# A change to a kernel

A Trainium2 kernel in raw Bass. Each change is traced through the code before it is run; then its result is given, and at the end why.

## The inputs

From the reference program:

~~~python
kernel_name = 'mk_hybrid_d1_jaxref_r8_84e0f1'
~~~

The reference program's inputs, by name, type and shape:

~~~text
L0_attn_a_u: float32 [1, 2048, 128]
L0_attn_a_D: float32 [128]
L0_attn_a_Lambda_re: float32 [64]
L0_attn_a_Lambda_im: float32 [64]
L0_attn_a_log_dt: float32 [128]
L0_attn_a_W_re: float32 [128, 64]
L0_attn_a_W_im: float32 [128, 64]
L0_attn_b_in_proj_w: float32 [384, 128]
L0_attn_b_in_proj_b: float32 [384]
L0_attn_b_out_proj_w: float32 [128, 128]
L0_attn_b_out_proj_b: float32 [128]
L0_ffn_Wqkv: float32 [6, 128, 3072]
L0_ffn_q_scale: float32 [6, 64]
L0_ffn_k_scale: float32 [6, 64]
L0_ffn_Wo: float32 [6, 1024, 128]
L0_ffn_ln_g: float32 [6, 128]
L0_ffn_ln_b: float32 [6, 128]
L0_ffn_W1: float32 [6, 128, 682]
L0_ffn_b1: float32 [6, 682]
L0_ffn_W2: float32 [6, 341, 128]
L0_ffn_b2: float32 [6, 128]
~~~

## The kernel

This version passes the check below. Parts that the changes do not touch are left out, as marked.

~~~python
import numpy as np
import concourse.bass as bass
from concourse import mybir
from contextlib import ExitStack
F32 = mybir.dt.float32
BF16 = mybir.dt.bfloat16
I32 = mybir.dt.int32
ALU = mybir.AluOpType
ACT = mybir.ActivationFunctionType
AX = mybir.AxisListType
P = 128
SEQ = 2048
TILES = SEQ // P
# ... lines 14 to 17 left out
DH = 64
WIN = 32
INNER = HEADS * DH
# ... lines 21 to 24 left out
PAIR = 2 * P
# ... lines 26 to 51 left out
    def phase_ends(self, but=()):
# ... lines 53 to 95 left out
def norm_phase(nc, g, name, split, ahead=None):
    with ExitStack() as c:
# ... lines 98 to 117 left out
        def _(pe):
# ... lines 119 to 124 left out
            def widen(b):
                pe.wait_ge(s_rs, b + 1)
                for t in range(4):
                    mm = nc.tensor.matmul(ps[:, b, t * P:t * P + P], rs[:, b, t:t + 1].to_broadcast([P, P]),
# ... lines 129 to 153 left out
        def _(dve):
            if split:
                nc.vector.memset(g.za[HALF:P, 0:1], 0.0)
            def centre(b):
                dve.wait_ge(s_mean, b + 1)
                nc.vector.tensor_tensor(xc[:, b, :], g.x[:, CH * b:CH * b + CH], ps[:, b, :],
                                        ALU.subtract).then_inc(s_xc, 1)
# ... lines 161 to 163 left out
            def scale(b):
                dve.wait_ge(s_wide, b + 1)
                if split:
                    for h in range(2):
                        rows = slice(h * HALF, h * HALF + HALF)
                        nc.vector.tensor_tensor(own(g.za, h, CH * b, CH), xc[rows, b, :], ps[rows, b, :], ALU.mult)
                else:
                    nc.vector.tensor_tensor(g.za[:, CH * b:CH * b + CH], xc[:, b, :], ps[:, b, :], ALU.mult)
            for b in range(3):
                centre(b)
            invert(0)
            centre(3)
# ... lines 176 to 182 left out
        g.sem.phase_ends(but=kept)
class Stack:
    CONSTS = 16 * 8
    def __init__(self, nc, g, c, name):
# ... lines 187 to 193 left out
        self.rope = sb("rope", [P, TILES, 4, DH])
        self.qks = sb("qks", [P, DEPTH, 4, DH])
        self.b1c = sb("b1c", [P, DEPTH, 2, NCH])
        self.b2c = sb("b2c", [P, DEPTH])
        self.lng = sb("lng", [P, DEPTH])
        self.lnb = sb("lnb", [P, DEPTH])
# ... lines 200 to 205 left out
        self.consts, self.rope_in = g.sem("f_consts"), g.sem("f_rope_in")
# ... lines 207 to 218 left out
    def load(self, sp):
        d = self.g.d
        rope = d["rope"].rearrange("p (t f d) -> p t f d", t=TILES, f=4)
        n = 0
        for dst, src in ((self.rope[:, 0:4, :, :], rope[:, 0:4, :, :]),
                         (self.qks[:, :, :, :], d["qk_scale"].partition_broadcast(P)),
                         (self.mask[:, :, :], d["mask"].rearrange("p (a b) -> p a b", a=2)),
                         (self.carry_w[:, :], d["carry"]),
                         (self.b2c[:, :], d["b2"]), (self.lng[:, :], d["ln_g"]), (self.lnb[:, :], d["ln_b"]),
# ... lines 228 to 233 left out
        sp.dma_start(self.rope[:, 4:TILES, :, :], rope[:, 4:TILES, :, :]).then_inc(self.rope_in, 16)
# ... lines 235 to 240 left out
def stack_phase(nc, g, name, st, out=None):
    with ExitStack() as c:
# ... lines 243 to 246 left out
        w_qkv, w_o, w_1, w_2, rope, qks = st.w_qkv, st.w_o, st.w_1, st.w_2, st.rope, st.qks
        b1c, b2c, lng, lnb, mask, carry_w = st.b1c, st.b2c, st.lng, st.lnb, st.mask, st.carry_w
        qT, kT, aT, vA = st.qT, st.kT, st.aT, st.vA
        consts, rope_in, qkv_in, o_in, ff_in = st.consts, st.rope_in, st.qkv_in, st.o_in, st.ff_in
        xst = sb("xst", [P, 2, P])
        tab = sb("tab", [P, 2, 4, DH])
        sq = sb("sq", [P, 2, INNER])
        rot1 = sb("rot1", [P, 2, INNER])
        rot2 = sb("rot2", [P, 2, INNER])
# ... lines 256 to 267 left out
        xc = sb("xc", [P, PAIR])
        xq = sb("xq", [P, PAIR])
        xd = sb("xd", [P, 2])
        xr = sb("xr", [P, 2])
        xm = sb("xm", [P, PAIR])
        xn = sb("xn", [P, PAIR])
        gel = sb("gel", [P, NCH, PAIR])
        hT = sb("hT", [P, NCH, PAIR])
# ... lines 276 to 278 left out
        s_mm, oA_mm, o_mm, y_mm = sem("s_mm"), sem("oA_mm"), sem("o_mm"), sem("y_mm")
        q_sq, k_sq, v_sb = sem("q_sq"), sem("k_sq"), sem("v_sb")
        qT_sb, kT_sb, aT_sb, oT_sb = sem("qT_sb"), sem("kT_sb"), sem("aT_sb"), sem("oT_sb")
        exp_done = sem("exp_done")
        x_in = [sem("x_in0"), sem("x_in1")]
        q_rot, k_rot = sem("q_rot"), sem("k_rot")
# ... lines 285 to 288 left out
        tab_done, carry_done, q_add, k_add, a_done = (sem("tab_done"), sem("carry_done"), sem("q_add"),
# ... lines 290 to 294 left out
        xr_done, xr_mm, xm_done, xn_done = sem("xr_done"), sem("xr_mm"), sem("xm_done"), sem("xn_done")
        gel_done, h_done, za_done = sem("gel_done"), sem("h_done"), sem("za_done")
        block_end = c.enter_context(ExitStack())
        block = block_end.enter_context(nc.Block())
        def wait(eng, sm, value):
            if not isinstance(value, int) or value > 0:
                eng.wait_ge(sm, value)
        x_sum, out_stored = sem("x_sum"), sem("out_stored")
        CONSTS = st.CONSTS
        def walk(eng, pair, apart=False):
            on, off = (True, True), (False, False)
            every = dict(S1=True, S2=on, S3=on, S4=on, FS=True, FP=True)
            start = [dict(every, S2=(False, True), S3=off, S4=off, FS=False, FP=False),
                     dict(every, S4=(False, True), FS=False, FP=False),
                     dict(every, FP=False)]
            for L in range(DEPTH):
                for p in range(4):
                    pair(L=L, p=p, G=L * PAIRS + p, **(start[p] if L == 0 and p < 3 else every))
                with eng.Fori(4, PAIRS - 1 if apart else PAIRS) as p:
                    pair(L=L, p=p, G=L * PAIRS + p, **every)
                if apart:
                    pair(L=L, p=PAIRS - 1, G=L * PAIRS + PAIRS - 1, **every)
            pair(L=DEPTH, p=0, G=DEPTH * PAIRS, S1=False, S2=(True, False), S3=on, S4=on, FS=True, FP=True)
            pair(L=DEPTH, p=1, G=DEPTH * PAIRS + 1, S1=False, S2=off, S3=off, S4=(True, False), FS=True, FP=True)
            pair(L=DEPTH, p=2, G=DEPTH * PAIRS + 2, S1=False, S2=off, S3=off, S4=off, FS=False, FP=True)
        def layer_o(L, p, e):
            return L - 1 if isinstance(p, int) and 2 * p + e < 3 else L
        def heads(ap):
            return ap.rearrange("p (h d) -> p h d", d=DH)
        def each_head(ap):
            return ap.rearrange("p (h a) -> p h a", a=1).to_broadcast([P, HEADS, DH])
        def back(L, p, n):
            if isinstance(p, int) and p < n:
                return L - 1, PAIRS + p - n
            return L, p - n
        @block.sync
        def _(sp):
            g.sem.clear_earlier(sp)
            def load_x(p, e):
                sp.dma_start(xst[:, e, :], shifted(g.za, p * PAIR + e * P, P)).then_inc(x_in[e], 16)
            load_x(0, 0)
            load_x(0, 1)
            def pair(L, p, G, S1, S2, S3, S4, FS, FP):
                if not S1:
                    return
                for e in range(2):
                    T = G * 2 + e
                    sp.wait_ge(v_sb, T + 1)
                    if isinstance(p, int) and p == PAIRS - 1:
                        if L + 1 < DEPTH:
                            load_x(0, e)
                    else:
                        load_x(p + 1, e)
                    if e == 1 and S3[e]:
                        sp.wait_ge(oT_sb, T - 1)
                    sp.dma_start(vB[WIN:P, e, :], vA[0:P - WIN, e, :]).then_inc(vB_dma, 16)
                    sp.dma_start(vB[0:WIN, e, :], vA[P - WIN:P, 1 - e, :]).then_inc(vB_dma, 16)
                if isinstance(p, int) and L + 1 < DEPTH:
                    if p == 1:
                        wait(sp, v_mm, L * TILES)
                        st.load_qkv(sp, L + 1)
                    if p == 2:
                        wait(sp, y_mm, L * TILES)
                        st.load_o(sp, L + 1)
                    if p == 3:
                        wait(sp, y2_mm, L * PAIRS)
                        st.load_ff(sp, L + 1)
            walk(sp, pair, apart=True)
            sp.wait_ge(vB_dma, 32 * DEPTH * TILES)
            for e in range(2):
                sp.wait_ge(x_in[e], 16 * DEPTH * PAIRS)
            sp.wait_ge(qkv_in, 16 * DEPTH)
            sp.wait_ge(o_in, 16 * DEPTH)
            sp.wait_ge(ff_in, 48 * DEPTH)
            if out is not None:
                for b in range(4):
                    sp.wait_ge(x_sum, b + 1)
                    sp.dma_start(out[:, b * CH:b * CH + CH], g.x[:, b * CH:b * CH + CH]).then_inc(out_stored, 16)
                sp.wait_ge(out_stored, 64)
        @block.tensor
        def _(pe):
            pe.wait_ge(consts, CONSTS)
            def pair(L, p, G, S1, S2, S3, S4, FS, FP):
                for e in range(2):
                    tile_step(L, p, G, e, S1, S2[e], S3[e], S4[e], FS, FP)
            def tile_step(L, p, G, e, S1, S2, S3, S4, FS, FP):
                T = G * 2 + e
                first = isinstance(p, int) and p == 0 and e == 1
                Lf = back(L, p, 3)[0]
                pz = back(L, p, 2)[1]
                def query_product():
                    if isinstance(p, int) and p == 0 and e == 0:
                        pe.wait_ge(qkv_in, 16 * (L + 1))
                    pe.wait_ge(x_in[e], 16 * G + 16)
                    wait(pe, v_sb, T)
                    for j in range(2):
                        mm = nc.tensor.matmul(ps[3][:, j * CH:j * CH + CH], xst[:, e, :],
                                              w_qkv[:, L % 2, j * CH:j * CH + CH], start=True, stop=True)
                    mm.then_inc(q_mm, 1)
                def query_transposes():
                    pe.wait_ge(q_n, T)
                    wait(pe, sub_done, T - 1)
                    for j in range(HP):
                        mm = nc.tensor.transpose(ps[0][:, j * P:j * P + P], qn[:, 1 - e, j * P:j * P + P],
                                                 g.ident[:, :])
                    mm.then_inc(qT_mm, 1)
                def spread_roots():
                    pe.wait_ge(xr_done, G - 2)
                    if S4:
                        pe.wait_ge(oT_sb, T - 2)
                    for t in range(2):
                        mm = nc.tensor.matmul(ps[2][:, CH + t * P:CH + t * P + P],
                                              xr[:, t:t + 1].to_broadcast([P, P]), g.ident[:, :],
                                              start=True, stop=True, skip_group_check=True)
                    mm.then_inc(xr_mm, 1)
                def key_product():
                    if e == 0:
                        if FS:
                            wait(pe, xd_done, G - 2)
                        if FP:
                            wait(pe, za_done, G - 3)
                    else:
                        if FS:
                            wait(pe, xc_done, G - 1)
                        if FP:
# ... lines 420 to 432 left out
                def projection():
                    Lo = layer_o(L, p, e)
                    if isinstance(p, int) and p == 1 and e == 1:
                        pe.wait_ge(o_in, 16 * (Lo + 1))
                    pe.wait_ge(oT_sb, T - 2)
                    if FP and e == 1:
# ... lines 439 to 443 left out
                def scores():
                    pe.wait_ge(kT_sb, T)
                    pe.wait_ge(carry_done, T)
                    for b in range(2):
# ... lines 448 to 454 left out
                        nc.tensor.matmul(out, pick, m.to_broadcast([r.stop - r.start, 4, P]),
# ... lines 456 to 467 left out
                def weight_transposes():
                    pe.wait_ge(a_done, T - 1)
                    if S4:
                        pe.wait_ge(zb_done, T - 2)
                    if FP and e == 0:
# ... lines 473 to 477 left out
                def keys_read():
                    if S1:
                        pe.wait_ge(k_sq, T + 1)
                        pe.wait_ge(k_rot, T + 1)
                    elif e == 0:
                        pe.wait_ge(za_done, G - 3)
                def token_means():
# ... lines 485 to 488 left out
                    nc.tensor.matmul(ps[1][:, 0:PAIR], g.mean_w[:, :], shifted(g.zb, pz * PAIR, PAIR),
                                     start=True, stop=True).then_inc(mean_mm, 1)
                def token_variances():
                    keys_read()
                    pe.wait_ge(xq_done, G - 1)
                    if FP and not S1:
# ... lines 495 to 499 left out
                def second_product():
                    keys_read()
                    pe.wait_ge(h_done, G - 2)
                    for j, (f0, fn) in enumerate(FCH):
                        mm = nc.tensor.matmul(ps[1][:, CH:CH + PAIR], w_2[0:fn, Lf % 2, j, :], hT[0:fn, j, :],
                                              start=(j == 0), stop=(j == NCH - 1))
                    mm.then_inc(y2_mm, 1)
                def value_product():
                    pe.wait_ge(q_sq, T + 1)
                    pe.wait_ge(q_rot, T + 1)
# ... lines 510 to 514 left out
                def attend():
                    pe.wait_ge(aT_sb, T - 1)
                    for u, through in ((1, oA_mm), (0, o_mm)):
# ... lines 518 to 520 left out
                        for hp in range(HP):
                            for h2 in range(2):
                                h = 2 * hp + h2
                                out = ps[2][64 * h2:64 * h2 + 64, hp * P:hp * P + P]
                                mm = nc.tensor.matmul(
                                    out.rearrange("p (a b i) -> p a b i", a=2, b=2)[:, :, u, :],
                                    v[:, e, h * DH:h * DH + DH],
# ... lines 528 to 530 left out
                def first_product():
                    pe.wait_ge(xn_done, G - 2)
                    if isinstance(p, int) and p == 3:
                        pe.wait_ge(ff_in, 48 * (Lf + 1))
                    if FS:
# ... lines 536 to 538 left out
                    for j, (f0, fn) in enumerate(FCH):
                        mm = nc.tensor.matmul(ps[1][0:fn, j * PAIR:(j + 1) * PAIR], w_1[:, Lf % 2, f0:f0 + fn],
                                              xn[:, :], start=True, stop=True, skip_group_check=True)
                    mm.then_inc(ha_mm, 1)
                    if S3:
                        pe.wait_ge(oT_sb, T - 1)
                    else:
                        pe.wait_ge(gel_done, G - 3)
                        if S4:
                            pe.wait_ge(zb_done, T - 2)
                    for j, (f0, fn) in enumerate(FCH):
                        mm = nc.tensor.matmul(ps[2][0:fn, j * PAIR:j * PAIR + PAIR],
                                              w_1[:, Lf % 2, FF + f0:FF + f0 + fn],
                                              xn[:, :], start=True, stop=True, skip_group_check=True)
# ... lines 553 to 555 left out
                if S2:
                    query_transposes()
                if e == 0:
                    if FP:
# ... lines 560 to 562 left out
                    if S2:
                        key_transposes()
                    if S4:
                        projection()
                    if S2:
                        scores()
                    if S3:
                        weight_transposes()
                    if FS:
# ... lines 572 to 574 left out
                    if S3:
                        attend()
                    if FP:
                        first_product()
                else:
                    if S4:
# ... lines 581 to 583 left out
                    if S2:
# ... lines 585 to 587 left out
                    if S3:
                        weight_transposes()
                    if S2:
                        scores()
                    if FS:
                        token_variances()
                    if S3:
                        attend()
                    if FP:
# ... lines 597 to 599 left out
        def _(act):
            act.wait_ge(consts, CONSTS)
            def pair(L, p, G, S1, S2, S3, S4, FS, FP):
                for e in range(2):
                    tile_step(L, p, G, e, S1, S2[e], S3[e], FS, FP)
            def tile_step(L, p, G, e, S1, S2, S3, FS, FP):
                T = G * 2 + e
                Lf = back(L, p, 3)[0]
# ... lines 608 to 616 left out
                def query_squares():
                    act.wait_ge(q_rot, T + 1)
                    wait(act, q_n2, T)
                    nc.scalar.activation(sq[:, 0, :], ps[3][:, :], ACT.Square).then_inc(q_sq, 1)
                def keys_out():
                    act.wait_ge(kT_mm, T)
                    wait(act, carry_done, T - 1)
                    nc.scalar.activation(kT[:, 1 - e, :, WIN:WIN + P],
                                         ps[0][:, :].rearrange("p (a c) -> p a c", c=P), ACT.Copy).then_inc(kT_sb, 1)
                def key_squares():
                    act.wait_ge(k_rot, T + 1)
                    wait(act, k_n2, T)
                    nc.scalar.activation(sq[:, 1, :], ps[1][:, :], ACT.Square).then_inc(k_sq, 1)
                def weights_out():
                    act.wait_ge(aT_mm, T - 1)
                    wait(act, o_mm, T - 2)
                    for wg in range(2):
                        r = slice(64 * wg, 64 * wg + 64)
                        last = nc.scalar.activation(
                            aT[r, :, :, :, wg, :].rearrange("p a b c d -> p (a b c) d"),
                            ps[2][r, :].rearrange("p (a c) -> p a c", c=WIN), ACT.Copy)
                    last.then_inc(aT_sb, 1)
                def centred_squares():
                    act.wait_ge(xc_done, G - 1)
                    wait(act, var_mm, G - 2)
                    nc.scalar.activation(xq[:, :], xc[:, :], ACT.Square).then_inc(xq_done, 1)
                def norm_roots():
                    act.wait_ge(n_max, T + 1)
                    nc.scalar.activation(nd[:, :], nx[:, :], ACT.Sqrt).then_inc(n_dev, 1)
                def deviations():
                    act.wait_ge(var_mm, G - 1)
                    wait(act, xr_done, G - 2)
                    nc.scalar.activation(xd[:, :], ps[1][:, 0:2], ACT.Sqrt, bias=g.eps[:, 0:1]
                                         ).then_inc(xd_done, 1)
                def output_out():
                    act.wait_ge(o_mm, T - 1)
                    wait(act, y_mm, T - 2)
                    nc.scalar.activation(oT[:, :, :].rearrange("p a b -> p (a b)"), ps[2][:, :], ACT.Copy
                                         ).then_inc(oT_sb, 1)
                def values_out():
                    act.wait_ge(v_mm, T + 1)
                    wait(act, oA_mm, T - 1)
                    wait(act, vB_dma, 32 * T)
                    nc.scalar.activation(vA[:, e, :], ps[3][:, :], ACT.Copy).then_inc(v_sb, 1)
                def gates():
                    act.wait_ge(hg_mm, G - 2)
                    wait(act, h_done, G - 3)
                    for j, (f0, fn) in enumerate(FCH):
                        last = nc.scalar.activation(gel[0:fn, j, :], ps[2][0:fn, j * PAIR:j * PAIR + PAIR], ACT.Gelu,
                                                    bias=b1c[0:fn, Lf, 1, j:j + 1])
                    last.then_inc(gel_done, 1)
                def exponentials():
                    act.wait_ge(sub_done, T)
# ... lines 670 to 704 stand in the diff
            dve.wait_ge(consts, CONSTS)
# ... lines 706 to 716 stand in the diff
                nc.vector.tensor_tensor(rot2[:, x, :].rearrange("p (h a d) -> p h a d", a=2, d=half), swapped,
                                        sin.to_broadcast([P, HEADS, 2, half]), ALU.mult).then_inc(done, 1)
            def tile_step(L, p, G, e, S1, S2, S3, S4, FS, FP):
# ... lines 720 to 737 stand in the diff
                    wait(dve, y2_mm, G - 3)
                    for j, (f0, fn) in enumerate(FCH):
                        last = nc.vector.scalar_tensor_tensor(hT[0:fn, j, :],
                                                              ps[1][0:fn, j * PAIR:(j + 1) * PAIR],
                                                              b1c[0:fn, Lf, 0, j:j + 1], gel[0:fn, j, :],
                                                              ALU.add, ALU.mult)
                    last.then_inc(h_done, 1)
# ... lines 745 to 757 stand in the diff
                    for h in range(2):
                        last = nc.vector.tensor_tensor(own(g.zb, h, pt * PAIR + (1 - e) * P, P),
                                                       own(g.za, h, pt * PAIR + (1 - e) * P, P),
                                                       ps[2][h * HALF:h * HALF + HALF, 0:P], ALU.add)
                    last.then_inc(zb_done, 1)
                def norms():
                    dve.wait_ge(q_sq, T + 1)
                    nc.vector.tensor_reduce(n2[:, 0:HEADS], heads(sq[:, 0, :]), AX.X, ALU.add).then_inc(q_n2, 1)
                    dve.wait_ge(k_sq, T + 1)
                    nc.vector.tensor_reduce(n2[:, HEADS:2 * HEADS], heads(sq[:, 1, :]), AX.X, ALU.add
                                            ).then_inc(k_n2, 1)
                    dve.wait_ge(k_n2, T + 1)
                    nc.vector.tensor_scalar(nx[:, :], n2[:, :], 1e-24, None, ALU.max).then_inc(n_max, 1)
                def centre():
                    dve.wait_ge(mean_mm, G - 1)
                    wait(dve, xm_done, G - 2)
                    nc.vector.tensor_tensor(xc[:, :], shifted(g.zb, pz * PAIR, PAIR), ps[1][:, 0:PAIR],
                                            ALU.subtract).then_inc(xc_done, 1)
                def maxima():
                    dve.wait_ge(s_mm, T)
                    nc.vector.tensor_reduce(smax[:, :], heads(ps[0][:, :]), AX.X, ALU.max).then_inc(max_done, 1)
                def inverse_norms():
                    dve.wait_ge(n_dev, T + 1)
                    nc.vector.reciprocal(ny[:, :], nd[:, :]).then_inc(n_inv, 1)
                def subtract_maxima():
                    dve.wait_ge(max_done, T)
                    wait(dve, aT_mm, T - 2)
                    nc.vector.tensor_tensor(heads(prob[:, 1 - e, :]), heads(ps[0][:, :]), each_head(smax[:, :]),
                                            ALU.subtract).then_inc(sub_done, 1)
                def scale_queries():
                    dve.wait_ge(n_inv, T + 1)
                    wait(dve, qT_mm, T - 1)
                    dve.wait_ge(q_add, T + 1)
                    nc.vector.tensor_tensor(heads(qn[:, e, :]), heads(rot1[:, 0, :]), each_head(ny[:, 0:HEADS]),
                                            ALU.mult).then_inc(q_n, 1)
                def inverse_deviations():
                    dve.wait_ge(xd_done, G - 1)
                    wait(dve, xr_mm, G - 2)
                    nc.vector.reciprocal(xr[:, :], xd[:, :]).then_inc(xr_done, 1)
                def add_feed_forward():
                    dve.wait_ge(y2_mm, G - 2)
                    for h in range(2):
                        r = slice(h * HALF, h * HALF + HALF)
                        last = nc.vector.scalar_tensor_tensor(own(g.za, h, pf * PAIR, PAIR), ps[1][r, CH:CH + PAIR],
# ... lines 802 to 843 stand in the diff
                pair(L=L, p=p, **on)
                if L == DEPTH:
                    for b in ((0, 1, 2), (), (3,))[p]:
                        wait(dve, za_done, (DEPTH - 1) * PAIRS + 2 * b + 2)
                        for h in range(2):
                            r = slice(h * HALF, h * HALF + HALF)
                            cols = slice(b * CH, b * CH + CH)
                            last = nc.vector.tensor_tensor(g.x[r, cols], g.x[r, cols], own(g.za, h, b * CH, CH),
                                                           ALU.add)
                        last.then_inc(x_sum, 1)
            walk(dve, lambda **on: sums(pair, **on))
        @block.gpsimd
        def _(pool):
            pool.wait_ge(consts, CONSTS)
            def pair(L, p, G, S1, S2, S3, S4, FS, FP):
                for e in range(2):
# ... lines 860 to 872 stand in the diff
                    wait(pool, k_rot, T - 1)
                    nc.gpsimd.tensor_tensor(kT[:, 1 - e, :, 0:WIN], kT[:, e, :, P:P + WIN],
# ... lines 875 to 887 stand in the diff
                    pool.wait_ge(k_add, T + 1)
                    wait(pool, kT_mm, T - 1)
                    nc.gpsimd.tensor_tensor(heads(kn[:, e, :]), heads(rot1[:, 1, :]),
                                            each_head(ny[:, HEADS:2 * HEADS]), ALU.mult).then_inc(k_n, 1)
            walk(pool, pair)
        block_end.close()
        g.sem.phase_ends()
def col(buf, index, stride, off, n=1):
    names = "abcd"[:len(buf.shape) - 1]
    flat = buf[tuple([slice(None)] * len(buf.shape))]
    if len(names) > 1:
        flat = flat.rearrange("p %s -> p (%s)" % (" ".join(names), " ".join(names)))
    return flat[:, bass.ds(index * stride + off, n)]
def conv_phase(nc, g):
    with ExitStack() as c:
        def sb(n, shape, dt=F32):
            return c.enter_context(nc.sbuf_tensor("cv_" + n, shape, dt))
        def sem(n):
            return g.sem("cv_" + n)
        prm = sb("prm", [P, 2 * NS])
        lam = sb("lam", [P, 2 * NS])
        cold = sb("cold", [P, 2])
        steps = sb("steps", [P, 2, 8, NS])
        dt_ = sb("dt", [P, 1])
        elr = sb("elr", [P, NS])
        ab = sb("ab", [P, 2, NS])
        ea = sb("ea", [P, 2, 8, NS])
        th = sb("th", [P, 2, 8, NS])
        turns = sb("turns", [P, 2, 2 * 8 * NS])
        ang = sb("ang", [P, 2, 2 * 8 * NS])
        sc = sb("sc", [P, 2, 2 * 8 * NS])
        mag = sb("mag", [P, 2 * 8 * NS])
        z = sb("z", [P, 2, 2, 8, NS])
        u = sb("u", [P, 4, 8, NS])
        uw = sb("uw", [P, 2, 8, NS])
        prod = sb("prod", [P, 8, 8 * NS])
        prod2 = sb("prod2", [P, 8, 8 * NS])
        taps = sb("taps", [P, LK])
        pad = sb("pad", [P, P])
        toep = sb("toep", [P, BLK, 3, 4, BLK])
        ut = sb("ut", [P, NBLK + 2, BLK])
        y = sb("y", [P, NBLK, BLK])
        yT = sb("yT", [P, SEQ])
        ps = c.enter_context(nc.psum_tensor("cv_ps", [P, 4, CH], F32))
        kd = nc.dram_tensor("taps_scratch", [P, P], F32, kind="Internal").ap()
        loaded, exps, chain = sem("loaded"), sem("exps"), sem("chain")
        args_done, trig_done, pad_done = sem("args_done"), sem("trig_done"), sem("pad_done")
        pad_stored, toep_zero, toep_in = sem("pad_stored"), sem("toep_zero"), sem("toep_in")
        ut_done, conv_mm, y_done = sem("ut_done"), sem("conv_mm"), sem("y_done")
# ... lines 937 to 973 left out
        def _(dve):
# ... lines 975 to 985 left out
            link(v.tensor_scalar(ab[:, 0, :], elr[:, :], dt_[:, 0:1], -1.0, ALU.mult, ALU.mult))
            link(v.tensor_scalar(ab[:, 1, :], lam[:, NS:2 * NS], dt_[:, 0:1], None, ALU.mult))
            st = steps[:, :, :, :].rearrange("p a b n -> p (a b) n")
            for part, dst in ((0, ea), (1, th)):
                v.tensor_tensor(dst[:, :, :, :].rearrange("p a b n -> p (a b) n"), st,
                                ab[:, part:part + 1, :].to_broadcast([P, 16, NS]), ALU.mult).then_inc(args_done, 1)
            dve.wait_ge(args_done, 2)
            t_ = th[:, :, :, :].rearrange("p a b n -> p (a b n)")
            for k, quarter in ((0, 0.0), (1, 0.25)):
                link(v.tensor_scalar(turns[:, k, :], t_, 1.0 / TWO_PI, quarter, ALU.mult, ALU.add))
            link(v.tensor_scalar(turns[:, :, :], turns[:, :, :], ROUND, None, ALU.add))
            link(v.tensor_scalar(turns[:, :, :], turns[:, :, :], -ROUND, None, ALU.add))
            for k in range(2):
                link(v.scalar_tensor_tensor(ang[:, k, :], turns[:, k, :], -TURN_HI, t_, ALU.mult, ALU.add))
            link(v.scalar_tensor_tensor(ang[:, :, :], turns[:, :, :], -TURN_LO, ang[:, :, :], ALU.mult, ALU.add))
            link(v.tensor_scalar(ang[:, 1, :], ang[:, 1, :], TWO_PI / 4, None, ALU.add))
            v.tensor_scalar(ang[:, :, :], ang[:, :, :], SIN_MAX, -SIN_MAX, ALU.min, ALU.max).then_inc(args_done, 1)
            dve.wait_ge(trig_done, 1)
            link(v.tensor_tensor(z[:, :, :, :, :].rearrange("p s a b n -> p s (a b n)"), sc[:, :, :],
                                 mag[:, :].rearrange("p (o n) -> p o n", o=1).to_broadcast([P, 2, 2 * 8 * NS]),
                                 ALU.mult))
            wre = prm[:, 0:NS].rearrange("p (o n) -> p o n", o=1).to_broadcast([P, 8, NS])
            wim = prm[:, NS:2 * NS].rearrange("p (o n) -> p o n", o=1).to_broadcast([P, 8, NS])
            for k, (w, s) in enumerate(((wre, 1), (wim, 0), (wre, 0), (wim, 1))):
                link(v.tensor_tensor(u[:, k, :, :], z[:, s, 1, :, :], w, ALU.mult))
            link(v.tensor_tensor(uw[:, 0, :, :], u[:, 0, :, :], u[:, 1, :, :], ALU.subtract))
            link(v.tensor_tensor(uw[:, 1, :, :], u[:, 2, :, :], u[:, 3, :, :], ALU.add))
            for k, dst in ((0, prod), (1, prod2)):
                for a in range(8):
                    ins = v.tensor_tensor(dst[:, a, :].rearrange("p (b n) -> p b n", b=8),
                                          z[:, 1 - k, 0, :, :],
                                          uw[:, k, a:a + 1, :].to_broadcast([P, 8, NS]), ALU.mult)
# ... lines 1018 to 1020 left out
            link(v.tensor_reduce(taps[:, :].rearrange("p (a b) -> p a b", a=8),
                                 prod[:, :, :].rearrange("p a (b n) -> p a b n", b=8), AX.X, ALU.add))
            link(v.tensor_copy(pad[:, BLK - 1:BLK - 1 + LK], taps[:, :]))
            v.tensor_tensor(pad[:, BLK - 1:BLK], taps[:, 0:1], cold[:, 1:2], ALU.add).then_inc(pad_done, 1)
            dve.wait_ge(y_done, 4)
            link(v.transpose(yT[:, :], y[:, :, :].rearrange("p a b -> p (a b)")))
            v.tensor_tensor(g.x[:, :], g.x[:, :], yT[:, :], ALU.add)
# ... lines 1028 to 1082 left out
def causal_phase(nc, g, st):
# ... lines 1084 to 1107 left out
        through = 0 if r < 0 else h * PER_HEAD + sum(JT - x for x in range(j + 1))
# ... lines 1109 to 1134 left out
    with ExitStack() as c:
# ... lines 1136 to 1236 left out
        def _(pe):
# ... lines 1238 to 1250 left out
            def score(u):
# ... lines 1252 to 1254 left out
                slot = 2 * (u % 2)
# ... lines 1256 to 1258 left out
                for c0 in range(0, cols, CH):
                    w = min(CH, cols - c0)
                    diag = hf * 2 * CH + c0 + w == (i + 1) * P
                    mm = nc.tensor.matmul(ps[:, slot + c0 // CH, 0:w], qs[:, b, pos[i]:pos[i] + P],
                                          ks[:, b, hf * 2 * CH + c0:hf * 2 * CH + c0 + w],
                                          start=True, stop=not diag, skip_group_check=True)
                    if diag:
                        mm = nc.tensor.matmul(ps[:, slot + c0 // CH, w - P:w], g.identb[:, :], masks[:, 0, :],
# ... lines 1267 to 1338 left out
        def _(dve):
            v = nc.vector
            dve.wait_ge(loaded, st.LOADS)
            for x in range(2):
                for b in range(4):
# ... lines 1344 to 1350 left out
                    v.tensor_scalar(dst, src, bcol[:, x:x + 1],
                                    float(BD) ** -0.5 if x == 0 else 1.0, ALU.add, ALU.mult).then_inc(full_done, 1)
# ... lines 1353 to 1366 left out
            for b in range(4):
                for t in range(4):
                    last = v.tensor_tensor(va[:, 4 * b + t, :, 0:BD],
                                           ps[:, b, t * P:t * P + P].rearrange("p (h d) -> p h d", h=BH),
                                           bv[:, :].rearrange("p (h d) -> p h d", h=BH), ALU.add)
            last.then_inc(v_done, 1)
            def reduce(u):
# ... lines 1374 to 1376 left out
                slot = 2 * (u % 2)
# ... lines 1378 to 1380 left out
                v.tensor_reduce(mpart[:, head % 2, hf, col_:col_ + 1],
                                ps[:, slot:slot + 2, :].rearrange("p a b -> p (a b)")[:, 0:cols], AX.X, ALU.max
# ... lines 1383 to 1388 left out
            def split_max(head):
# ... lines 1390 to 1393 left out
                v.tensor_scalar(nm[:, :], ps[0:JT, bank, 0:P], -1.0, None, ALU.mult).then_inc(m_split, 1)
# ... lines 1395 to 1425 left out
            def divide(b):
                s = slice(b * CH, b * CH + CH)
                dve.wait_ge(wide_mm, b + 1)
                v.tensor_tensor(ctxn[:, s], ctx[:, s], ps[:, b, :], ALU.mult).then_inc(ctx_done, 1)
            def add_out(b):
                dve.wait_ge(y_mm, b + 1)
                for odd in range(2):
# ... lines 1433 to 1435 left out
                    v.scalar_tensor_tensor(xv, yv, bcol[:, 2:3], xv, ALU.add, ALU.add)
# ... lines 1437 to 1489 left out
def constants():
    bfloat16 = mybir.dt.np(BF16)
    half = np.arange(0, DH, 2, dtype=np.float32)
    inv_freq = (1.0 / np.float32(10000.0) ** (half / np.float32(DH))).astype(np.float32)
    t = np.arange(SEQ, dtype=np.float32)
    freqs = (t[:, None] * inv_freq[None, :]).astype(np.float32).astype(np.float64)
    base = (half.astype(np.float64) + 0.4 * DH) / (1.4 * DH)
# ... lines 1497 to 1502 left out
    rope = np.stack(tabs, 1).reshape(TILES, P, 4 * DH).transpose(1, 0, 2).reshape(P, -1).astype(np.float32)
# ... lines 1504 to 1510 left out
    return {
        "rope": rope, "carry": carry,
# ... lines 1513 to 1527 left out
def layout(inputs):
# ... lines 1529 to 1538 left out
    half = DH // 2
# ... lines 1540 to 1563 left out
~~~

## The check

Each version is built for the chip and then run in the instruction-level simulator with its race detector on. The run must end, and the outputs must be finite and agree with the reference within bounds. A version can fail by a data race, a semaphore race, a deadlock, NaN or inf, wrong values, a read of memory that it has not written, or a refusal by the build. The simulator fills memory that was never written with NaN and refuses most reads of bytes that still belong to an earlier tile. The race detector takes semaphore waits and drains, with what follows from them, as order. Queue order serves between TensorE's matmuls and transposes, except in the row-tile case below; on another engine it does not order a compute instruction's write after an earlier compute instruction's read, whatever the distance. It also counts as data races, when nothing orders them, two engines on one PSUM bank and 32-partition quadrant, reads included; two matmuls from different row tiles of one tiling mode into one bank and quadrant; and two Pool instructions in which different Q7 cores both read or both write the same 16 partitions, the cores being counted from each operand's start partition. A wait on an engine's compute instruction covers its earlier compute instructions. Most reads of SBUF or PSUM bytes last written under another tensor's name are refused, padding included.

## Change 1, to the kernel above

~~~diff
--- before.py
+++ after.py
@@ -670,35 +670,43 @@
                     nc.scalar.activation(prob[:, 1 - e, :], prob[:, 1 - e, :], ACT.Exp).then_inc(exp_done, 1)
                 if S2:
                     queries_out()
-                if S1:
-                    query_squares()
-                if S2:
-                    keys_out()
-                if S1:
-                    key_squares()
-                if S3:
-                    weights_out()
                 if e == 0:
-                    if FS:
-                        centred_squares()
-                    if S1:
-                        norm_roots()
+                    if S2:
+                        keys_out()
+                    if S1:
+                        query_squares()
+                        key_squares()
                     if S3:
-                        output_out()
-                    if S1:
-                        values_out()
-                    if FP:
-                        gates()
-                else:
+                        weights_out()
                     if S1:
                         norm_roots()
                         values_out()
                     if S3:
                         output_out()
+                    if S2:
+                        exponentials()
+                    if FP:
+                        gates()
+                    if FS:
+                        centred_squares()
+                else:
+                    if S1:
+                        query_squares()
+                    if S2:
+                        keys_out()
+                    if S1:
+                        key_squares()
+                    if S3:
+                        weights_out()
+                    if S1:
+                        norm_roots()
+                        values_out()
                     if FS:
                         deviations()
-                if S2:
-                    exponentials()
+                    if S2:
+                        exponentials()
+                    if S3:
+                        output_out()
             walk(act, pair)
         @block.vector
         def _(dve):
@@ -706,11 +714,12 @@
             def pair(L, p, G, S1, S2, S3, S4, FS, FP):
                 for e in range(2):
                     tile_step(L, p, G, e, S1, S2[e], S3[e], S4[e], FS, FP)
-            def rotate(x, slot, T, e, done):
+            def turn_cos(x, slot, e):
                 src = ps[slot][:, :].rearrange("p (h d) -> p h d", d=DH)
                 cos = tab[:, e, 2 * x, :].rearrange("p (a d) -> p a d", a=1)
                 nc.vector.tensor_tensor(rot1[:, x, :].rearrange("p (h d) -> p h d", d=DH), src,
                                         cos.to_broadcast([P, HEADS, DH]), ALU.mult)
+            def turn_sin(x, slot, e, done):
                 half = DH // 2
                 swapped = ps[slot][:, :].rearrange("p (h a d) -> p h a d", a=2, d=half)[:, :, ::-1, :]
                 sin = tab[:, e, 2 * x + 1, :].rearrange("p (o a d) -> p o a d", o=1, a=2)
@@ -720,18 +729,22 @@
                 T = G * 2 + e
                 Lf, pf = back(L, p, 3)
                 pz = back(L, p, 2)[1]
-                def rotate_queries():
+                def queries_cos():
                     dve.wait_ge(q_mm, T + 1)
                     dve.wait_ge(tab_done, T + 1)
                     wait(dve, q_n, T)
-                    rotate(0, 3, T, e, q_rot)
+                    turn_cos(0, 3, e)
+                def queries_sin():
+                    turn_sin(0, 3, e, q_rot)
                 def normalise():
                     dve.wait_ge(xr_mm, G - 2)
                     nc.vector.tensor_tensor(xm[:, :], xc[:, :], ps[2][:, CH:CH + PAIR], ALU.mult).then_inc(xm_done, 1)
+                def gain():
                     dve.wait_ge(xm_done, G - 2)
                     wait(dve, hg_mm, G - 3)
-                    nc.vector.tensor_scalar(xn[:, :], xm[:, :], lng[:, Lf:Lf + 1], lnb[:, Lf:Lf + 1],
-                                            ALU.mult, ALU.add).then_inc(xn_done, 1)
+                    nc.vector.scalar_tensor_tensor(xn[:, :], xm[:, :], lng[:, Lf:Lf + 1],
+                                                   lnb[:, Lf:Lf + 1].to_broadcast([P, PAIR]), ALU.mult, ALU.add
+                                                   ).then_inc(xn_done, 1)
                 def gate():
                     dve.wait_ge(ha_mm, G - 2)
                     dve.wait_ge(gel_done, G - 2)
@@ -745,13 +758,16 @@
                 def denominators():
                     dve.wait_ge(exp_done, T - 1)
                     nc.vector.tensor_reduce(ssum[:, :], heads(prob[:, e, :]), AX.X, ALU.add).then_inc(sum_done, 1)
+                def inverse_denominators():
                     dve.wait_ge(sum_done, T - 1)
                     wait(dve, a_done, T - 2)
                     nc.vector.reciprocal(sinv[:, :], ssum[:, :]).then_inc(inv_done, 1)
-                def rotate_keys():
+                def keys_cos():
                     dve.wait_ge(k_mm, T + 1)
                     wait(dve, k_n, T)
-                    rotate(1, 1, T, e, k_rot)
+                    turn_cos(1, 1, e)
+                def keys_sin():
+                    turn_sin(1, 1, e, k_rot)
                 def add_attention():
                     pt = back(L, p, 2 - e)[1]
                     dve.wait_ge(y_mm, T - 2)
@@ -802,42 +818,59 @@
                                                               b2c[r, Lf:Lf + 1],
                                                               own(g.zb, h, pf * PAIR, PAIR), ALU.add, ALU.add)
                     last.then_inc(za_done, 1)
-                if S1:
-                    rotate_queries()
                 if e == 0:
+                    if S3:
+                        denominators()
+                        inverse_denominators()
+                    if S1:
+                        queries_cos()
+                        keys_cos()
                     if FP:
                         normalise()
+                    if S1:
+                        queries_sin()
+                        keys_sin()
+                    if S4:
+                        add_attention()
+                    if S1:
+                        norms()
+                    if FP:
+                        gain()
+                    if S2:
+                        maxima()
+                    if FS:
+                        centre()
+                    if S2:
+                        subtract_maxima()
+                    if S1:
+                        inverse_norms()
+                        scale_queries()
+                else:
                     if S3:
                         denominators()
                     if S1:
-                        rotate_keys()
+                        queries_cos()
+                    if FP:
+                        gate()
+                    if S1:
+                        queries_sin()
+                    if S3:
+                        inverse_denominators()
                     if S4:
                         add_attention()
                     if S1:
+                        keys_cos()
+                        keys_sin()
                         norms()
-                    if FS:
-                        centre()
-                else:
-                    if FP:
-                        gate()
-                    if S3:
-                        denominators()
-                    if S4:
-                        add_attention()
-                    if S1:
-                        rotate_keys()
-                        norms()
-                if S2:
-                    maxima()
-                if S1:
-                    inverse_norms()
-                if S2:
-                    subtract_maxima()
-                if S1:
-                    scale_queries()
-                if e == 1:
+                    if S2:
+                        maxima()
+                        subtract_maxima()
+                    if S1:
+                        inverse_norms()
                     if FS:
                         inverse_deviations()
+                    if S1:
+                        scale_queries()
                     if FP:
                         add_feed_forward()
             def sums(pair, L, p, **on):
@@ -860,13 +893,6 @@
                     tile_step(L, p, G, e, S1, S2[e], S3[e])
             def tile_step(L, p, G, e, S1, S2, S3):
                 T = G * 2 + e
-                if S1:
-                    if L == 0 and isinstance(p, int) and p == 2 and e == 0:
-                        pool.wait_ge(rope_in, 16)
-                    nc.gpsimd.tensor_tensor(
-                        tab[:, e, :, :].rearrange("p f d -> p (f d)"),
-                        col(rope, p * 2 + e, 4 * DH, 0, 4 * DH), col(qks, L, 4 * DH, 0, 4 * DH),
-                        ALU.mult).then_inc(tab_done, 1)
                 if S2:
                     wait(pool, kT_sb, T - 1)
                     wait(pool, s_mm, T - 2)
@@ -875,13 +901,19 @@
                                             carry_w[:, :].rearrange("p (a b) -> p a b", b=1).to_broadcast(
                                                 [P, HP, WIN]), ALU.mult).then_inc(carry_done, 1)
                 if S1:
-                    pool.wait_ge(q_rot, T + 1)
-                    nc.gpsimd.tensor_tensor(rot1[:, 0, :], rot1[:, 0, :], rot2[:, 0, :], ALU.add).then_inc(q_add, 1)
+                    if L == 0 and isinstance(p, int) and p == 2 and e == 0:
+                        pool.wait_ge(rope_in, 16)
+                    nc.gpsimd.tensor_tensor(
+                        tab[:, e, :, :].rearrange("p f d -> p (f d)"),
+                        col(rope, p * 2 + e, 4 * DH, 0, 4 * DH), col(qks, L, 4 * DH, 0, 4 * DH),
+                        ALU.mult).then_inc(tab_done, 1)
                 if S3:
                     pool.wait_ge(inv_done, T - 1)
                     nc.gpsimd.tensor_tensor(heads(prob[:, e, :]), heads(prob[:, e, :]), each_head(sinv[:, :]),
                                             ALU.mult).then_inc(a_done, 1)
                 if S1:
+                    pool.wait_ge(q_rot, T + 1)
+                    nc.gpsimd.tensor_tensor(rot1[:, 0, :], rot1[:, 0, :], rot2[:, 0, :], ALU.add).then_inc(q_add, 1)
                     pool.wait_ge(k_rot, T + 1)
                     nc.gpsimd.tensor_tensor(rot1[:, 1, :], rot1[:, 1, :], rot2[:, 1, :], ALU.add).then_inc(k_add, 1)
                     pool.wait_ge(n_inv, T + 1)
~~~

### Trace

1. Hunks in order.
 - ACT, e=0: `keys_out` moves ahead of `query_squares`. `values_out` moves ahead of `output_out`. `exponentials` moves ahead of `gates` and `centred_squares`.
 - ACT, e=1: `output_out` goes last. Touched, among others: ps[0..3], sq, kT, aT, oT, vA, gel, xq, prob.
 - DVE: `rotate` splits into `turn_cos` (rot1) and `turn_sin` (rot2, with the increment).
 - DVE: `normalise` loses `gain`, which becomes a `scalar_tensor_tensor` with lnb broadcast. `denominators` loses `inverse_denominators`.
 - DVE bodies for e=0 and e=1 are reordered.
 - Pool: the tab product moves behind the carry, and the q_add addition moves behind the a_done product.

2. Counts. T = 2G+e. `start` turns S2 on at T=1, S3 at T=2, S4 at T=3. So tile T makes `q_rot` T+1, `exp_done` T, `a_done` and `oT_sb` T-1, and `zb_done` T-2. `o_mm` and `oA_mm` become T-1 through `attend` of tile T.

3. Split rotation: can the squares run between the halves? `query_squares` waits `q_rot` T+1, which only `turn_sin` raises, and a wait on it covers the earlier `turn_cos`. Write after read on rot1[:,0] has `wait(dve, q_n, T)`; on rot1[:,1] it has `wait(dve, k_n, T)`. rot2[:,0] was read by Pool before `q_add` T, awaited in `scale_queries` of the previous tile; rot2[:,1] before `k_n` T. Closed.

4. tab: Pool now writes it after the carry. The readers of slot e were the rotations of tile T-2. Pool waited `k_rot` T at the end of tile T-1, which covers them. `queries_cos` waits `tab_done` T+1, and the `keys_cos` that follows on the same engine inherits that wait. Does the carry stall it? It needs `kT_sb` T-1, `s_mm` T-2 and `k_rot` T-1, all from earlier tiles. No cycle.

5. Gain operand: `lnb[:, Lf:Lf + 1].to_broadcast([P, PAIR])` is an SBUF stream with step 0, [128, 256] like xm, starting at partition 0. The scalar lng stays per partition, and lnb is loaded under `consts`. The arithmetic is the same, (xm·g)+b. xm is read after `xm_done` G-2; xn is rewritten after `hg_mm` G-3. The next write of xm comes after `gate` waited `ha_mm`, which follows `xn_done`. Legal and ordered.

6. Deadlock in e=0, middle trip, G=5, T=10. DVE starts with `exp_done` 9 (ACT, tile 9) and `a_done` 8 (Pool, tile 9). `keys_cos` waits `k_mm` 11; the printed waits of `key_product` are `xd_done` 3 and `za_done` 2, both from the previous pair. ACT `keys_out` waits `kT_mm` 10, with nothing printed in that chain asking for `q_sq` 11. `norms` waits `k_sq` 11, which ACT raises after `keys_out`. `maxima` waits `s_mm` 10; `scores` precedes `weight_transposes` on PE. `centre` waits `mean_mm` 4, and the token means do not need `sub_done` 10 by any printed line. `first_product` waits `xn_done` 3 (gain already issued) and `oT_sb` 9, which ACT raises before `exponentials`. `gates` then follows `hg_mm` 3. No loop.

7. Deadlock in e=1, T=11. `gate` waits `gel_done` 3, raised by ACT in tile 10. Pool waits `inv_done` 10 before q_add; DVE gives it after `queries_sin` without needing q_add 12. ACT `exponentials` waits `sub_done` 11, and PE has `scores` before `attend`; `output_out` then waits `o_mm` 10. Closed.

8. `values_out` ahead of `output_out` in e=0. Who relied on the old order? `values_out` has `wait(act, oA_mm, T - 1)`, `act.wait_ge(v_mm, T + 1)` and `wait(act, vB_dma, 32 * T)`, then raises `v_sb`. `output_out` holds `act.wait_ge(o_mm, T - 1)`. Formerly, in e=0, `output_out` came first, so `v_sb` T+1 also implied `o_mm` T-1. In e=1 it came later, as it does now.

9. The consumer is SP: `sp.wait_ge(v_sb, T + 1)`, then `if e == 1 and S3[e]: sp.wait_ge(oT_sb, T - 1)`, then `sp.dma_start(vB[WIN:P, e, :], vA[0:P - WIN, e, :])`. The extra wait exists for e=1 only. For e=0 the write to vB[:, 0] rests on `v_sb` alone.

10. Who reads vB[:, 0] then? `attend` of tile T runs `for u, through in ((1, oA_mm), (0, o_mm))` with `v[:, e, ...]`. The choice of `v` is among left-out lines. However, `values_out` overwrites vA[:, e] after `oA_mm` alone, so the u=1 pass is the one reading vA, leaving the u=0 pass, ended by `o_mm`, with vB[:, e].

11. Trip T=10, e=0. PE issues the u=1 matmuls (`oA_mm` 9), then the u=0 matmuls reading vB[:, 0] (`o_mm` 9). ACT has passed `aT_sb` 9 and `norm_roots`; `values_out` passes on `oA_mm` 9 and raises `v_sb` 11. SP wakes and its DMA writes vB[:, 0], while PE may still stream the u=0 pass.

12. Does another wait close it? ACT's `weights_out` in this tile waits `o_mm` T-2 = 8, the previous tile's attend. SP's own waits are `v_sb`, plus `oT_sb` T-1 from the e=1 turn of the previous pair: `oT_sb` 8 at T=9, again the previous tile. `load_x` adds none. `vB_dma` 320 concerns earlier DMAs. The DMA runs apart from PE, so no queue order applies. The first occurrence is T=2, the first S3 tile: SP needs `v_sb` 3, ACT needs `oA_mm` 1, and nothing requires `o_mm` 1. The pair stays open on every even tile with S1 and S3.

13. Remaining places. Moving `output_out` last in e=1 leaves SP's `oT_sb` T-1 wait in force there. PSUM: `first_product` rewrites ps[2] after `oT_sb` T-1, and `key_product` of e=1 rewrites ps[1] after `xc_done` G-1; both still hold.

14. Weighing: the builder has nothing new to refuse, and no cycle appears in the printed waits. The lost ordering between the `o_mm` matmuls' read of vB[:, 0] and SP's DMA write is present on every schedule as a missing wait, and is met at the first steady tile. Wrong values would depend on timing, while the detector judges ordering. The forecast is a data race on vB. The residual doubt is the unseen selection of `v`.

Verdict before the run: it fails with a data race (chance of passing: 6 in 100).

### Result

The version failed with a data race.

~~~text
RaceCondition: Single-core race (core 0)
WRITE(f1_vB) without proper synchronization with prior op READ(f1_vB) which is PE instruction #311, but this WRITE is only synchronized with PE instructions through #310. The current op is SDMA packets on HWDGE queue of SP (qSPDynamicHW) engines 0,1,2,3,4,5,6,7,8,9,10,11,12,13,14,15 (#44 on engine 0).
Prior Instruction I-1292 :  PE Matmult wait:S[f_vB_dma]>=32 out=[dt.float32@f1_ps2_set:[[1024, 64], [64, 2], [1, 32]]] in=[dt.float32@f1_aT_set:[[2048, 128], [1, 64]], dt.float32@f1_vB_set:[[2048, 128], [1, 64]]] start_tensor_calc=True stop_tensor_calc=True tile_size=(128, 64) tile_position=(0, 0) 
Current Instruction I-595 :  SP DMACopy out=[dt.float32@f1_vB_set+65536:[[2048, 96], [1, 1024]]] in=[dt.float32@f1_vA_set:[[2048, 96], [1, 1024]]] queue=qSPDynamicHW mode=Copy oob_is_err=True cce_op=AluOpType.bypass single_packet=False ant_dge_precooked=False  update:S[f_vB_dma]+=16
~~~

## Trying a fix

Steps 8 to 12 found this fault. The message's WRITE is SP's DMA (I-595) into vB[WIN:P, 0]; its READ is PE instruction #311, ordered only through #310. A repair must put `o_mm` T-1 before that DMA; `oT_sb` T-1 on even tiles supplies it and keeps the new ACT order.

~~~diff
--- before.py
+++ after.py
@@ -346,5 +346,5 @@
                     else:
                         load_x(p + 1, e)
-                    if e == 1 and S3[e]:
+                    if S3[e]:
                         sp.wait_ge(oT_sb, T - 1)
                     sp.dma_start(vB[WIN:P, e, :], vA[0:P - WIN, e, :]).then_inc(vB_dma, 16)
~~~

`output_out` waits `o_mm` T-1 before it raises `oT_sb` T-1, so both DMAs now follow every read of vB[:, e]. The new risk is a cycle: ACT reaches `output_out` of tile T before `values_out` of T+1 asks for `vB_dma` 32*(T+1), and `load_x` stays ahead of the wait. The attend in the message needs only `vB_dma` 32 from tile 0. A second hidden fault in later tiles is the remaining doubt. Chance of passing: 84 in 100.

The patched version passed the check.

The run confirms that an `oT_sb` T-1 wait on even tiles removes the race, that no cycle follows, and that no second fault shows in the simulator; the patched version was not run on a chip. It cures the fault and keeps the new ACT order. It orders a little more than the fault needs: the even-tile DMAs also wait for ACT's copy in `output_out`, not just for the matmuls that read `vB`.

## Why change 1 failed

The rule is the checker's: semaphore waits and drains, with what follows from them, order accesses, and a DMA against PE has no queue order. Before the change, ACT's e=0 order put `output_out`, with its wait for the last reader, ahead of `values_out`, so `v_sb` carried that wait to SP. The Trainium skill's architecture page says that engines synchronise only through semaphores and calls unsynchronised concurrent access to the same memory a real hazard, so a chip lacks the order as well; whether its timing would ever lose data was not tried.

The trace in hindsight. The forecast was right, by the true cause; steps 8 to 12 decided it and hold. Step 10 rested on left-out lines for the choice of `v`; the message settles it, since the matmul that it names reads `f1_vB`. The deadlock steps 6 and 7 also leaned on unprinted parts of the tensor queue; the patched version, which keeps that order, supports them in the simulator. Step 14 places the race at the first steady tile; the message's wait for `vB_dma` 32 puts it at T=2, a start-up tile with FS and FP off, as step 12 counted. No second fault was named, and none showed.

To carry over. When instructions on one engine are reordered, list for each semaphore they raise which earlier waits on that engine its consumers inherited, and check that every access that relied on such a wait, by a DMA or by an engine, is still ordered, directly or through another chain of waits.
